# A change to a kernel

A Trainium2 kernel in raw Bass. Each change is traced through the code before it is run; then its result is given, and at the end why.

## The inputs

From the reference program:

~~~python
kernel_name = 'mk_flamingo_gated_d2_seqx_r4_f5c8e8'
~~~

The reference program's inputs, by name, type and shape:

~~~text
x: float32 [4, 512, 256]
ctx_1024: float32 [4, 512, 256]
mask_BxS2_bk1: bool [4, 512]
mask_SxS2_fk1: float32 [512, 512]
g_xattn: float32 [2]
g_ffn: float32 [2]
L0_xattn_relative_bias: float32 [1, 16, 512, 512]
L0_xattn_Wq: float32 [256, 256]
L0_xattn_bq: float32 [256]
L0_xattn_Wk: float32 [256, 256]
L0_xattn_bk: float32 [256]
L0_xattn_Wv: float32 [256, 256]
L0_xattn_bv: float32 [256]
L0_xattn_Wo: float32 [256, 256]
L0_xattn_bo: float32 [256]
L0_ffn_Wp1: float32 [256, 128]
L0_ffn_bp1: float32 [128]
L0_ffn_Wp2: float32 [128, 8]
L0_ffn_bp2: float32 [8]
L0_ffn_W1: float32 [8, 256, 512]
L0_ffn_b1: float32 [8, 512]
L0_ffn_W2: float32 [8, 512, 256]
L0_ffn_b2: float32 [8, 256]
L0_ffn_Wo: float32 [256, 256]
L0_ffn_bo: float32 [256]
L1_xattn_Wq: float32 [256, 256]
L1_xattn_bq: float32 [256]
L1_xattn_Wk: float32 [256, 256]
L1_xattn_bk: float32 [256]
L1_xattn_Wv: float32 [256, 256]
L1_xattn_bv: float32 [256]
L1_xattn_Wo: float32 [256, 256]
L1_xattn_bo: float32 [256]
L1_ffn_gate_w: float32 [8, 256]
L1_ffn_experts_gate_up: float32 [8, 704, 256]
L1_ffn_experts_down: float32 [8, 256, 352]
L1_ffn_shared_gate_w: float32 [704, 256]
L1_ffn_shared_up_w: float32 [704, 256]
L1_ffn_shared_down_w: float32 [256, 704]
L1_ffn_shared_expert_gate_w: float32 [1, 256]
~~~

## The kernel

This version passes the check below. Parts that the changes do not touch are left out, as marked.

~~~python
from contextlib import ExitStack
import concourse.bass as bass
from concourse import mybir
ALU = mybir.AluOpType
ACT = mybir.ActivationFunctionType
F32 = mybir.dt.float32
BF16 = mybir.dt.bfloat16
U32 = mybir.dt.uint32
U8 = mybir.dt.uint8
I32 = mybir.dt.int32
P = 128
HP = P // 2
B, S, D = 4, 512, 256
H, DH = 16, 16
N = B * S
DC = D // P
TT = N // P
QT = S // P
E0, F0, NAV = 8, 512, 128
E1, I1, SI = 8, 352, 704
GW = P // B
HG = 4
VW = 32
SCALE = 1.0 / DH ** 0.5
# ... lines 25 to 33 stand in the diff
SLOT_TILES = -(-(2 * TT + E1 - 1) // 4) * 4
USED_TILES = 2 * TT + E1 - 1
LAST_STEP = USED_TILES - (SLOT_TILES - 4)
TAIL = SI - 5 * P
UP_COLS = 5 * P + 2 * TAIL
SHARED_COLS = [[(0, 0, 0, I1), (I1, 1, 0, 3 * P - I1), (UP_COLS, 0, I1, I1), (UP_COLS + I1, 1, I1, 3 * P - I1)],
# ... lines 40 to 46 left out
def load_context(eng, w, a, layer, ld):
    L = f"L{layer}_xattn_"
    eng.dma_start(w.qk[:, 1, :, :], a[L + "Wk"].rearrange("(c p) n -> p c n", p=P)).then_inc(ld.k, 16)
    eng.dma_start(w.bqk[:, 1, :], a[L + "bk"]).then_inc(ld.k, 16)
    for b in range(B):
        eng.dma_start(w.cT[:, :, b * S:(b + 1) * S],
                      a["ctxT"].rearrange("(c p) n -> p c n", p=P)[:, :, b * S:(b + 1) * S]).then_inc(ld.ctx[b], 16)
def load_rest(eng, sb, w, at, a, layer, ld):
    L = f"L{layer}_xattn_"
    if layer == 0:
        eng.dma_start(w.m8[:, :], a["keymask"]).then_inc(ld.mask, 16)
        eng.dma_start(sb.rawg[:, 0:2], a["g_xattn"].partition_broadcast(P)).then_inc(ld.gates, 16)
        eng.dma_start(sb.rawg[:, 2:4], a["g_ffn"].partition_broadcast(P)).then_inc(ld.gates, 16)
    eng.dma_start(w.bqk[:, 0, :], a[L + "bq"]).then_inc(ld.q, 16)
    eng.dma_start(w.bv[:, :], a[L + "bv"].partition_broadcast(P)).then_inc(ld.v, 16)
    if layer == 0:
        for b in range(B):
            eng.dma_start(sb.x[:, QT * b:QT * (b + 1), :], a["x"][b].rearrange("(t p) d -> p t d", p=P)
                          ).then_inc(ld.x[b], 16)
    eng.dma_start(w.v[:, :, :], a[L + "Wv"].rearrange("(c p) n -> p c n", p=P)).then_inc(ld.v, 16)
    eng.dma_start(w.qk[:, 0, :, :], a[L + "Wq"].rearrange("(c p) n -> p c n", p=P)).then_inc(ld.q, 16)
    eng.dma_start(w.bo[:, :], a[L + "bo"].partition_broadcast(P)).then_inc(ld.o, 16)
    eng.dma_start(w.o[:, :, :], a[L + "Wo"].rearrange("(c p) n -> p c n", p=P)).then_inc(ld.o, 16)
    if layer == 0:
        for j in range(2):
            load_bias(eng, at, a["bias"], 0, j)
    else:
        eng.dma_start(at.bias[:, 0, :, :], a["mask"].rearrange("(t p) k -> p t k", p=P)).then_inc(ld.mask, 16)
def load_bias(eng, at, bias_dram, hg, j):
    src = bias_dram.rearrange("(g j) (t p) k -> g j p t k", j=HG, p=P)
# ... lines 77 to 92 stand in the diff
    consts, gates_ready, q_scaled = sem(tag + "consts"), sem(tag + "gates_ready"), sem(tag + "q_scaled")
    stats_done, mv_done, var_ready = sem(tag + "stats_done"), sem(tag + "mv_done"), sem(tag + "var_ready")
    std_ready, rstd_ready = sem(tag + "std_ready"), sem(tag + "rstd_ready")
    norm_done, turned, xT_kept = sem(tag + "norm_done"), sem(tag + "turned"), sem(tag + "xT_kept")
    proj_done, head_done = sem(tag + "proj_done"), sem(tag + "head_done")
    rest_done, mid_done, low_done = sem(tag + "rest_done"), sem(tag + "mid_done"), sem(tag + "low_done")
    stored = [sem(tag + f"stored{i}") for i in range(PARTS)]
    NK = DC * B
    at.stored, at.loaded_ahead = stored, 1
    at.next_stored = [(stored[DC], 48), (stored[(NK + 1) % PARTS], 48 * ((NK + 1) // PARTS + 1))]
# ... lines 103 to 105 left out
    def place(n):
# ... lines 107 to 109 left out
    def part_rows(n, part):
        which, mo, b = place(n)
        return dram.qk[which, mo * H // 2:(mo + 1) * H // 2, part if which else 2 - part, :, b * S:(b + 1) * S]
    with nc.Block() as block:
        @block.sync
        def _(sp):
            if layer == 0:
                load_rest(sp, sb, w, at, a, layer, ld)
                sp.wait_ge(mask_kept, 1)
                sp.dma_start(dram.keymask, w.mf[:, :]).then_inc(mask_stored, 16)
            for n in range(NT):
                if n == NK + B:
                    sp.wait_ge(stored[0], 48 * (NK // PARTS + 1))
                    if layer == 0:
                        sp.wait_ge(mask_stored, 16)
                        sp.wait_ge(consts, 3)
                    load_qk(sp, at, dram, layer == 0, 0, 0)
                sp.wait_ge(mid_done, n + 1)
                sp.dma_start(part_rows(n, 1), sb.parts[:, n % PARTS, 1, :]).then_inc(stored[n % PARTS], 16)
                sp.wait_ge(low_done, n + 1)
                sp.dma_start(part_rows(n, 2), sb.parts[:, n % PARTS, 2, :]).then_inc(stored[n % PARTS], 16)
            sp.wait_ge(ld.o, 32)
        @block.gpsimd
        def _(pool):
            if layer == 0:
                nc.gpsimd.memset(sb.ident[:, :], 0.0).then_inc(consts, 1)
                pool.wait_ge(consts, 1)
# ... lines 137 to 143 stand in the diff
            nc.gpsimd.memset(at.vq[:, :, :, :, :], 0.0).then_inc(consts, 1)
            pool.wait_ge(consts, 4)
            nc.gpsimd.memset(at.vq[:, :, :, :, DH:DH + 1], 1.0).then_inc(consts, 1)
            pool.wait_ge(consts, 5)
            for n in range(NT):
                pool.wait_ge(mid_done, n + 1)
                if n >= PARTS:
                    pool.wait_ge(stored[n % PARTS], 48 * (n // PARTS))
                nc.gpsimd.tensor_tensor(sb.parts[:, n % PARTS, 2, :], sb.rest[:, n % 4, :], sb.parts[:, n % PARTS, 1, :],
                                        ALU.subtract).then_inc(low_done, 1)
        @block.tensor
        def _(pe):
# ... lines 156 to 167 left out
            def turn(g):
# ... lines 169 to 179 left out
                last.then_inc(turned, 1)
            def project(n):
                which, mo, b = place(n)
                if which == 0:
# ... lines 184 to 188 left out
                src = w.cT if which else sb.xT
                for c in range(DC):
                    last = nc.tensor.matmul(sb.ps[:, n % 4, :], w.qk[:, which, c, mo * P:(mo + 1) * P],
                                            src[:, c, b * S:(b + 1) * S], start=(c == 0), stop=(c == DC - 1))
# ... lines 193 to 198 left out
            pe.wait_ge(consts, 2)
# ... lines 200 to 211 left out
        def _(act):
            if layer == 0:
# ... lines 214 to 216 left out
                act.wait_ge(consts, 2)
            nc.scalar.activation(sb.warm[:, 0:1], sb.ident[:, 0:1], ACT.Sqrt)
            def head(n):
                which, mo, b = place(n)
                act.wait_ge(proj_done, n + 1)
                if n >= PARTS:
                    act.wait_ge(stored[n % PARTS], 48 * (n // PARTS))
                nc.scalar.activation(sb.parts[:, n % PARTS, 0, :], sb.ps[:, n % 4, :], ACT.Identity,
                                     bias=w.bqk[:, which, mo:mo + 1]).then_inc(head_done, 1)
                act.wait_ge(head_done, n + 1)
                act.dma_start(part_rows(n, 0), sb.parts[:, n % PARTS, 0, :]).then_inc(stored[n % PARTS], 16)
            def keep_x(g):
                act.wait_ge(turned, g + 1)
# ... lines 230 to 244 left out
            for n in range(NK + 2, NT):
                head(n)
                if layer == 0 and n == NT - 1:
                    load_bias(act, at, a["bias"], 0, 2)
            nc.scalar.activation(sb.warm[:, 1:2], sb.ident[:, 0:1], ACT.Exp)
        @block.vector
        def _(dve):
            def cut_parts(n):
                which, mo, b = place(n)
# ... lines 254 to 256 left out
                nc.vector.scalar_tensor_tensor(sb.rest[:, n % 4, :], sb.ps[:, n % 4, :], w.bqk[:, which, mo:mo + 1],
                                               sb.parts[:, n % PARTS, 0, :], ALU.add, ALU.subtract).then_inc(rest_done, 1)
                dve.wait_ge(rest_done, n + 1)
                if n >= PARTS:
                    dve.wait_ge(stored[n % PARTS], 48 * (n // PARTS))
                nc.vector.tensor_copy(sb.parts[:, n % PARTS, 1, :], sb.rest[:, n % 4, :]).then_inc(mid_done, 1)
            def keep_v(v):
                dve.wait_ge(v_done, v + 1)
                nc.vector.tensor_tensor(
                    sb.v[:, 2 * v:2 * v + 2, :], sb.ps[:, 4 + v % 4, :].rearrange("p (a d) -> p a d", a=2),
                    w.bv[:, :].unsqueeze(1).to_broadcast([P, 2, D]), ALU.add).then_inc(v_copied, 1)
# ... lines 268 to 272 left out
            def normalise(b):
                for t in range(QT * b, QT * b + QT):
                    nc.vector.tensor_scalar(sb.tok[:, t, 0:D], sb.x[:, t, :], sb.mv[:, t, 0:1], sb.rstd[:, t:t + 1],
                                            ALU.subtract, ALU.mult).then_inc(norm_done, 1)
# ... lines 277 to 287 left out
            nc.vector.tensor_scalar(sb.rstd[:, :], sb.mv[:, :, 1], EPS, None, ALU.add).then_inc(var_ready, 1)
            if layer == 0:
                dve.wait_ge(ld.mask, 16)
                nc.vector.tensor_scalar(w.mf[:, :], w.m8[:, :].bitcast(U8), 1.0, -NEG, ALU.subtract, ALU.mult).then_inc(mask_kept, 1)
# ... lines 292 to 295 left out
            nc.vector.tensor_scalar(w.qk[:, 0, :, :], w.qk[:, 0, :, :], SCALE, None, ALU.mult).then_inc(q_scaled, 1)
# ... lines 297 to 313 left out
            if layer == 1:
                dve.wait_ge(ld.mask, 16)
                nc.vector.tensor_scalar(at.bias[:, 0, :, :], at.bias[:, 0, :, :], MASK_C, None, ALU.mult)
            dve.wait_ge(ld.o, 32)
            nc.vector.tensor_scalar(w.bo[:, :], w.bo[:, :], sb.gates[:, layer:layer + 1], None, ALU.mult)
            for v in range(NV // 2, NV):
# ... lines 320 to 327 stand in the diff
    less_max = sem(tag + "less_max")
    pool_less_max = sem(tag + "pool_less_max")
    turned = sem(tag + "turned")
    exp0, exp1 = sem(tag + "exp0"), sem(tag + "exp1")
    v_ready = sem(tag + "v_ready")
    av_done = sem(tag + "av_done")
    out_kept = sem(tag + "out_kept")
# ... lines 335 to 341 stand in the diff
        for hg in range(GROUPS):
# ... lines 343 to 363 stand in the diff
        @block.sync
        def _(sp):
            def zero_slots(hg):
                sp.wait_ge(at.zeros_ready, 2)
                rows = slice(hg * SLOT_TILES // GROUPS, (hg + 1) * SLOT_TILES // GROUPS)
                dst = dram.xs.rearrange("(r p) d -> p r d", p=P)[:, rows, :]
                sp.dma_start(dst[:, :, 0:D], sb.zeros[:, :].unsqueeze(1).to_broadcast([P, SLOT_TILES // GROUPS, D])
                             ).then_inc(zeroed, 16)
                sp.dma_start(dst[:, :, D:DW], sb.spare[:, rows, :].bitcast(F32)).then_inc(zeroed, 16)
            def body(hg, first, last):
                for parts_stored, count in at.next_stored if first else ():
# ... lines 375 to 408 stand in the diff
                    for qt in range(QT):
                        for r in range(2):
                            rows, col = slice(r * HP, (r + 1) * HP), (kt % 2 * QT + qt) * HP
                            last = nc.tensor.transpose(sb.ps[:, 2 + kt // 2 * 2 + r, col:col + HP],
                                                       at.s[m % 4][rows, qt, kt * P:(kt + 1) * P],
                                                       sb.ident[rows, rows])
                    if kt % 2 == 1:
                        last.then_inc(turned, 1)
            def values(hg, b, kt):
                pe.wait_ge(exp1 if kt >= 2 else exp0, hg * M + HG * b + HG + 1)
# ... lines 419 to 421 left out
                for j in range(HG):
# ... lines 423 to 428 left out
            def turn_out(hg, b):
                pe.wait_ge(out_kept, hg * B + b + 2)
                place = out_place[hg * B + b]
                pe.wait_ge(*ring[place - 3])
                for qt in range(QT):
# ... lines 434 to 454 stand in the diff
                        values(hg, B - 1, kt)
                    turn_out(hg, B - 1)
            groups(pe, body)
        @block.vector
# ... lines 459 to 477 stand in the diff
                dve.wait_ge(out_turned, hg * B + b + 2)
                dve.wait_ge(out_done, hg * B + b + 1)
                nc.vector.reciprocal(at.rsum[:, :, :], turned_out(hg, b)[:, :, :, DH]).then_inc(sums_ready, 1)
            def normalise(hg, b):
                dve.wait_ge(sums_ready, hg * B + b + 1)
                dst = sb.tok[:, b * QT:(b + 1) * QT, 0:D].rearrange("p t (g f) -> p g t f", g=GROUPS)
                nc.vector.tensor_tensor(
# ... lines 485 to 503 stand in the diff
                    invert_sums(hg, B - 1)
                    normalise(hg, B - 1)
            groups(dve, body)
        @block.scalar
        def _(act):
# ... lines 509 to 519 stand in the diff
                nc.scalar.activation(at.pT[:, slot(m // HG, m % HG), 2 * half:2 * half + 2, :],
                                     sb.ps[:, 2 + 2 * half:4 + 2 * half, :], ACT.Exp).then_inc(done, 1)
            def keep_out(hg, b):
                act.wait_ge(av_done, hg * B + b + 1 + 2)
                act.wait_ge(out_turned, hg * B + b + 1)
# ... lines 525 to 531 stand in the diff
                for m in range(M):
                    b, j = m // HG, m % HG
# ... lines 534 to 544 stand in the diff
        @block.gpsimd
        def _(pool):
# ... lines 547 to 572 stand in the diff
    bias_added, proj_done, added = sem(tag + "bias_added"), sem(tag + "proj_done"), sem(tag + "added")
    stats_done, mv_done, var_ready = sem(tag + "stats_done"), sem(tag + "mv_done"), sem(tag + "var_ready")
    std_ready, rstd_ready = sem(tag + "std_ready"), sem(tag + "rstd_ready")
    norm_done, turned, xT_kept = sem(tag + "norm_done"), sem(tag + "turned"), sem(tag + "xT_kept")
    router_loaded = sem(tag + "router_loaded")
    gw_padded, gated, gate_kept = sem(tag + "gw_padded"), sem(tag + "gated"), sem(tag + "gate_kept")
# ... lines 579 to 582 left out
    with nc.Block() as block:
        @block.sync
        def _(sp):
# ... lines 586 to 588 left out
        def _(pe):
# ... lines 590 to 599 left out
            def turn_normed(g):
# ... lines 601 to 605 left out
                turn(g, 2 * (g % 2)).then_inc(turned, 1)
# ... lines 607 to 653 left out
        def _(pool):
            nc.gpsimd.memset(m.gw[:, :, E1 + 1:GW], 0.0).then_inc(gw_padded, 1)
            for g in range(QT):
                xs = tile_of(sb.x, g)
                nc.gpsimd.tensor_tensor(xs, xs, w.bo[:, :].unsqueeze(1).to_broadcast([P, B, D]),
                                        ALU.add).then_inc(bias_added, 1)
        @block.scalar
        def _(act):
# ... lines 662 to 670 left out
            def keep_normed(g):
                act.wait_ge(turned, g + 1)
# ... lines 673 to 688 left out
        def _(dve):
            def add(g):
                dve.wait_ge(bias_added, g + 1)
                for v in range(2):
                    dve.wait_ge(proj_done, 2 * g + v + 1)
                    xs = tile_of(sb.x, g)[:, 2 * v:2 * v + 2, :]
                    nc.vector.scalar_tensor_tensor(xs, sb.ps[:, 4 + 2 * (g % 2) + v, :].rearrange("p (a d) -> p a d", a=2), w.gate, xs,
                                                   ALU.mult, ALU.add).then_inc(added, 1)
            def statistics(g):
# ... lines 698 to 705 left out
                nc.vector.tensor_scalar(sb.rstd[:, B * g:B * (g + 1)], sb.mv[:, B * g:B * (g + 1), 1], EPS, None,
                                        ALU.add).then_inc(var_ready, 1)
            def normalise(g):
# ... lines 709 to 712 left out
                for b in range(B):
                    k = B * g + b
                    nc.vector.tensor_scalar(tile_of(sb.tok, g)[:, b, 0:D], tile_of(sb.x, g)[:, b, :], sb.mv[:, k, 0:1],
                                            sb.rstd[:, k:k + 1], ALU.subtract, ALU.mult).then_inc(norm_done, 1)
# ... lines 717 to 722 left out
def middle_phase(nc, sem, sb, w, at, a, dram, f, ld, stored, cleared, tag):
    turned, kept = sem(tag + "turned"), sem(tag + "kept")
# ... lines 725 to 734 left out
    hid_scaled, hid_added, consts = sem(tag + "hid_scaled"), sem(tag + "hid_added"), sem(tag + "consts")
# ... lines 736 to 743 left out
        after = [key[2 * b], key[2 * b + 1]] + (query[b - 1] if b else []) + (query[b] if b == B - 1 else [])
# ... lines 745 to 758 left out
    def part_rows(use, part):
        which, b, mo = use
        slot = part if which == "k" else 2 - part
        return dram.qk[1 if which == "k" else 0, mo * H // 2:(mo + 1) * H // 2, slot, :, b * S:(b + 1) * S]
    def bias_of(use):
        which = 1 if use[0] == "k" else 0
        return w.bqk[:, which, use[2]:use[2] + 1]
    with nc.Block() as block:
        @block.sync
        def _(sp):
# ... lines 769 to 773 left out
            L = "L1_xattn_"
            sp.dma_start(w.v[:, :, :], a[L + "Wv"].rearrange("(c p) n -> p c n", p=P)).then_inc(ld.v, 16)
            sp.dma_start(w.bv[:, :], a[L + "bv"].partition_broadcast(P)).then_inc(ld.v, 16)
            for b in range(B):
                sp.dma_start(w.cT[:, :, b * S:(b + 1) * S],
                             a["ctxT"].rearrange("(c p) n -> p c n", p=P)[:, :, b * S:(b + 1) * S]).then_inc(ld.ctx[b], 16)
            sp.dma_start(f.wo[:, :, :], a["L0_ffn_Wo"].rearrange("(c p) n -> p c n", p=P)).then_inc(rest_loaded, 16)
            for which, name, loaded in ((1, "k", ld.k), (0, "q", ld.q)):
                sp.dma_start(w.qk[:, which, :, :], a[L + "W" + name].rearrange("(c p) n -> p c n", p=P)).then_inc(loaded, 16)
                sp.dma_start(w.bqk[:, which, :], a[L + "b" + name]).then_inc(loaded, 16)
# ... lines 784 to 789 left out
            def store(m):
                slot = sb.parts[:, m % PARTS, :, :]
                sp.wait_ge(mid_done, m + 1)
                sp.dma_start(part_rows(cuts[m], 1), slot[:, 1, :]).then_inc(stored[m % PARTS], 16)
                sp.wait_ge(low_done, m + 1)
                sp.dma_start(part_rows(cuts[m], 2), slot[:, 2, :]).then_inc(stored[m % PARTS], 16)
# ... lines 796 to 803 left out
            sp.dma_start(at.bias[:, 0, :, :], a["mask"].rearrange("(t p) k -> p t k", p=P)).then_inc(ld.mask, 16)
# ... lines 805 to 808 left out
            for m in range(2, len(cuts)):
                for b in range(2):
                    if m == cuts.index(query[b][0]) + 4:
                        for use in (key[2 * b], query[b][0]):
                            k = cuts.index(use)
                            sp.wait_ge(stored[k % PARTS], 48 * (k // PARTS + 1))
# ... lines 815 to 818 left out
        def _(pool):
# ... lines 820 to 849 left out
        def _(pe):
# ... lines 851 to 908 left out
            def project(use):
                take_u(use)
                which, b, mo = use
# ... lines 912 to 917 left out
                src = w.cT if which == "k" else sb.xT
# ... lines 919 to 994 left out
        def _(act):
# ... lines 996 to 999 left out
            def root(k):
                rows = slice(QT * (k % B), QT * (k % B + 1))
# ... lines 1002 to 1006 left out
            def gelu(b, mo):
# ... lines 1008 to 1010 left out
                nc.scalar.activation(f.h[:, b % 2, mo, :], sb.ps[:, u_bank(ups[b][mo]), :], ACT.Gelu,
                                     bias=f.b1[:, b % 2, mo:mo + 1]).then_inc(gelu_done, 1)
            def head(use):
# ... lines 1014 to 1017 left out
                nc.scalar.activation(sb.parts[:, m % PARTS, 0, :], sb.ps[:, u_bank(use), :], ACT.Identity,
                                     bias=bias_of(use)).then_inc(head_done, 1)
# ... lines 1020 to 1058 left out
        def _(dve):
# ... lines 1060 to 1175 left out
    for dst, src in ((f.w1, args["L0_ffn_W1"]), (f.w2, args["L0_ffn_W2"])):
        sp.dma_start(dst[:, b % 2, :, :], src[bass.ds(e, 1), :, :].rearrange("e (c p) f -> (e p) c f", p=P)
                     ).then_inc(routed[b % 2], 16)
    for dst, src in ((f.b1, args["L0_ffn_b1"]), (f.b2, args["L0_ffn_b2"])):
        sp.dma_start(dst[:, b % 2, :], src[bass.ds(e, 1), :, :].rearrange("e p c -> (e p) c")
                     ).then_inc(routed[b % 2], 16)
def mixture_phase(nc, sem, sb, m, args, scr, zeroed, out):
# ... lines 1183 to 1208 left out
    out_done = sem("out_done")
# ... lines 1210 to 1221 left out
    def tiles(eng, body):
# ... lines 1223 to 1228 left out
    with nc.Block() as block:
        @block.sync
        def _(sp):
# ... lines 1232 to 1262 left out
        def _(pool):
# ... lines 1264 to 1322 left out
            for b in range(B):
                pool.wait_ge(y_loaded[b], 16 * 2)
                rows = slice(QT * b, QT * (b + 1))
# ... lines 1326 to 1328 left out
        def _(pe):
# ... lines 1330 to 1437 left out
        def _(act):
# ... lines 1439 to 1443 left out
            def shared_silu(blocks):
                for half, b in blocks:
                    for i in range(SC):
# ... lines 1447 to 1450 left out
                        src = slice(0, TAIL) if joint(half, i) else slice(0, P)
# ... lines 1452 to 1480 left out
        def _(dve):
# ... lines 1482 to 1490 left out
            def gating():
# ... lines 1492 to 1516 left out
                nc.vector.tensor_tensor(m.hot[:, 2, :, :], m.hot[:, 0, :, :], m.hot[:, 1, :, :], ALU.add).then_inc(hot_ready, 1)
# ... lines 1518 to 1552 left out
            def shared_prod(half, b, ready=0):
                for i in range(SC):
                    k, g, rows = shared_tile(half, b, i), half * B + b, shared_rows(half, i)
# ... lines 1556 to 1559 left out
                    nc.vector.tensor_tensor(hidden(half, b, i)[rows], m.g[rows, k % 2, :],
                                            sb.ps[rows, bank, :], ALU.mult).then_inc(s_prod, 1)
                    if i < ready:
                        expert_add(i)
            def shared_add(half, b):
                for q in range(QT):
                    t = b * QT + q
                    dve.wait_ge(s_down, half * TT + t + 1)
                    nc.vector.scalar_tensor_tensor(sb.x[:, t, :], sb.ps[:, down_bank(half, b, q), 0:D], m.w[:, 2, t:t + 1],
                                                   sb.x[:, t, :], ALU.mult, ALU.add).then_inc(x_added, 1)
            def expert_add(b):
                dve.wait_ge(x_added, b * QT + QT)
                dve.wait_ge(y_summed, b + 1)
                rows = slice(QT * b, QT * (b + 1))
                nc.vector.tensor_tensor(sb.x[:, rows, :], sb.x[:, rows, :], m.yg[1][:, rows, :],
                                        ALU.add).then_inc(y_added, 1)
# ... lines 1576 to 1594 left out
            def body(it, first, last):
                for u in range(step_tiles(last)):
# ... lines 1597 to 1599 left out
                    elif not first:
# ... lines 1601 to 1603 left out
            tiles(dve, body)
# ... lines 1605 to 1616 left out
def build(nc, a, out):
    ctx = ExitStack()
    with ctx:
        names = [0]
        layer_sems, used = [ctx.enter_context(ExitStack())], []
        def sem(name):
            used.append(layer_sems[0].enter_context(nc.semaphore(name)))
            return used[-1]
        def buffers(stack):
            def made(name, shape, dt):
                names[0] += 1
                return stack.enter_context(nc.sbuf_tensor(f"{name}_{names[0]}", shape, dt))
            return made
        def dram(name, shape, dt):
            return nc.dram_tensor(name, shape, dt, kind="Internal").ap()
        sb, buf = Names(), buffers(ctx)
        sb.x = buf("x", [P, TT, D], F32)
        sb.tok = buf("tok", [P, TT, DW], F32)
        sb.xT = buf("xT", [P, DC, N], F32)
        sb.ident = buf("ident", [P, P], F32)
        sb.stats = buf("stats", [P, TT, 6], F32)
        sb.mv = buf("mv", [P, TT, 2], F32)
        sb.std = buf("std", [P, TT], F32)
        sb.rstd = buf("rstd", [P, TT], F32)
        sb.gates = buf("gates", [P, 4], F32)
        sb.rawg = buf("rawg", [P, 4], F32)
        sb.gate03 = buf("gate03", [P, 1], F32)
        sb.warm = buf("warm", [P, 2], F32)
        sb.zeros = buf("zeros", [P, D], F32)
        sb.spare = buf("spare", [P, SLOT_TILES, DW - D], I32)
        sb.ps = ctx.enter_context(nc.psum_tensor("ps", [P, 8, 512], F32))
# ... lines 1648 to 1651 left out
        scratch.keymask = dram("keymask_scratch", [B, S], BF16)
        scratch.xs = dram("slots_in", [SLOT_TILES * P, DW], F32)
        scratch.ys = dram("slots_out", [2 * N + SLOT_TILES * P, D], F32)
        scratch.qk = [dram(f"qk_scratch{i}", [2, H, 3, DH, N], BF16) for i in range(2)]
        def input_loads(layer):
            ld, made = Names(), lambda name: ctx.enter_context(nc.semaphore(f"L{layer}_{name}_loaded"))
            ld.k, ld.v, ld.q, ld.o, ld.mask, ld.gates = [made(s) for s in ("k", "v", "q", "o", "mask", "gates")]
            ld.x, ld.ctx = [made(f"x{b}") for b in range(B)], [made(f"ctx{b}") for b in range(B)]
            return ld
# ... lines 1661 to 1668 stand in the diff
            aw.v = made("v", [P, DC, D], F32)
            aw.bqk = made("bqk", [P, 2, DC], F32)
            aw.bv = made("bv", [P, D], F32)
            aw.cT = made("cT", [P, DC, N], F32)
            sb.rest = made("rest", [P, 4, S], F32)
            sb.parts = made("parts", [P, PARTS, 3, S], BF16)
            aw.m8 = made("m8", [B, S // 4], U32)
            aw.mf = made("mf", [B, S], BF16)
        mem, pm, at = ExitStack(), ExitStack(), Names()
# ... lines 1678 to 1680 left out
        for layer in range(2):
            if layer == 0:
                at.qk_loaded = [sem(f"qk_loaded{i}") for i in range(2)]
            at.bias_loaded = [sem(f"bias_loaded{j}") for j in range(HG)]
            dr = Names()
            dr.qk, dr.keymask, dr.xs = scratch.qk[layer], scratch.keymask, scratch.xs
# ... lines 1687 to 1689 left out
            with ExitStack() as am:
                buf = buffers(am)
                s01 = buf("s", [P, 2, QT, S], F32)
                at.s = [s01[:, i, :, :] for i in range(2)] + [
                    sb.xT[:, i, :].rearrange("p (t k) -> p t k", t=QT) for i in range(2)]
                at.pT = buf("pT", [P, 2 * HG - 1, QT, S], F32)
                at.oT = buf("oT", [P, S], F32)
                at.nmax = buf("nmax", [P, 4, QT], F32)
                at.rsum = buf("rsum", [P, QT, HG], F32)
                zeroed = sem("zeroed") if layer == 1 else None
                attention_phase(nc, sem, sb, at, dr, a["bias"] if layer == 0 else None, zeroed, f"a{layer}_")
# ... lines 1701 to 1707 left out
            with ExitStack() as fm:
                if layer == 0:
# ... lines 1710 to 1724 left out
                    f.h = buf("h", [P, 2, F0 // P, S], F32)
                    f.rT = buf("rT", [P, DC, S], F32)
# ... lines 1727 to 1729 left out
                    next_dr.qk = scratch.qk[1]
                    stored = [ctx.enter_context(nc.semaphore(f"L1_stored{i}")) for i in range(PARTS)]
                    at.qk_loaded = [ctx.enter_context(nc.semaphore(f"L1_qk_loaded{i}")) for i in range(2)]
# ... lines 1733 to 1735 left out
                    middle_phase(nc, sem, sb, aw, at, a, next_dr, f, ld, stored, cleared, "m_")
                    first_layer.close()
                    at.stored, at.loaded_ahead, at.next_stored = stored, 2, []
# ... lines 1739 to 1760 left out
                    m.tiles = buf("tiles", [P, E1], F32)
# ... lines 1762 to 1790 left out
    for half in range(2):
# ... lines 1792 to 1794 left out
    for place, h, src, n in SHARED_COLS[half]:
# ... lines 1796 to 1798 left out
    for chunk, row, h, src, n in SHARED_ROWS[half]:
# ... lines 1800 to 1843 left out
~~~

## The check

Each version is built for the chip and then run in the instruction-level simulator with its race detector on. The run must end, and the outputs must be finite and agree with the reference within bounds. A version can fail by a data race, a semaphore race, a deadlock, NaN or inf, wrong values, a read of memory that it has not written, or a refusal by the build. The simulator fills memory that was never written with NaN and refuses most reads of bytes that still belong to an earlier tile.

## Change 1, to the kernel above

~~~diff
--- before.py
+++ after.py
@@ -25,9 +25,11 @@
 DW = D + 4
 EPS = 1e-5
 NEG = -1.0e30
+ACT_FIRST, ACT_PLAIN, ACT_EXTRA, EXTRA_HEAD = (0, 1), (0,), (0, 2), 2
 MASK_C = -1000000000.0
-RUNS = [(0, 3), (3, 2), (5, 1)]
-KS = DH * 6
+PASSES = 2
+RUNS = [(0, 0, 3), (1, 0, 2), (1, 2 * DH, 1)]
+KS = 2 * DH
 PARTS = 8
 STORED = 48 * (4 * B // PARTS)
 EARLY = 2
@@ -77,16 +79,19 @@
     eng.dma_start(at.bias[:, j, :, :], src[bass.ds(hg, 1), j, :, :, :].rearrange("g p t k -> (g p) t k")
                   ).then_inc(at.bias_loaded[j], 16)
 def load_qk(eng, at, dram, per_head_bias, hg, b):
-    for start, count in RUNS:
-        rows = slice(start * DH, (start + count) * DH)
-        for which, dst, first in ((0, at.qs, 3 - count), (1, at.ks, 0)):
-            src = dram.qk[which, :, first:first + count, :, b * S:(b + 1) * S].rearrange(
-                "(g j) s d t -> g (s d) j t", j=HG)
-            eng.dma_start(dst[rows, b % 2, :, :], src[bass.ds(hg, 1)].rearrange("g p j t -> (g p) j t")
-                          ).then_inc(at.qk_loaded[b % 2], 16)
-    if per_head_bias:
-        eng.dma_start(at.ks[KS:KS + 1, b % 2, :, :],
-                      dram.keymask[b:b + 1, :].unsqueeze(1).to_broadcast([1, HG, S])
+    for pas, row, count in RUNS:
+        row += 1 if per_head_bias and row == KS else 0
+        for half in range(2):
+            rows = slice(half * HP + row, half * HP + row + count * DH)
+            for which, dst, first in ((0, at.qs, 3 - count), (1, at.ks, 0)):
+                src = dram.qk[which, :, first:first + count, :, b * S:(b + 1) * S].rearrange(
+                    "(g j h) s d t -> g h (s d) j t", j=HG // 2, h=2)
+                eng.dma_start(dst[rows, b % 2, pas, :, :],
+                              src[bass.ds(hg, 1), half].rearrange("g p j t -> (g p) j t")
+                              ).then_inc(at.qk_loaded[b % 2], 16)
+    for half in range(2 if per_head_bias else 0):
+        eng.dma_start(at.ks[half * HP + KS:half * HP + KS + 1, b % 2, PASSES - 1, :, :],
+                      dram.keymask[b:b + 1, :].unsqueeze(1).to_broadcast([1, HG // 2, S])
                       ).then_inc(at.qk_loaded[b % 2], 16)
 def projection_phase(nc, sem, sb, w, at, a, dram, layer, ld, tag):
     mask_kept, mask_stored = sem(tag + "mask_kept"), sem(tag + "mask_stored")
@@ -137,7 +142,10 @@
                 nc.gpsimd.affine_select(out=sb.ident[:, :], in_=sb.ident[:, :], compare_op=ALU.not_equal, fill=1.0,
                                         base=0, pattern=[[-1, P]], channel_multiplier=1).then_inc(consts, 1)
                 pool.wait_ge(consts, 2)
-                nc.gpsimd.memset(at.qs[KS:KS + 1, :, :, :], 1.0).then_inc(consts, 1)
+                for half in range(2):
+                    ones = at.qs[half * HP + KS:half * HP + KS + 1, :, PASSES - 1, :, :]
+                    fill = nc.gpsimd.memset(ones, 1.0)
+                fill.then_inc(consts, 1)
                 pool.wait_ge(consts, 3)
             else:
                 pool.nop().then_inc(consts, 3)
@@ -320,8 +328,8 @@
                 keep_v(v)
 def attention_phase(nc, sem, sb, at, dram, bias_dram, zeroed, tag):
     per_head_bias = bias_dram is not None
-    K = KS + 1 if per_head_bias else KS
-    LOADS = 2 * len(RUNS) + (1 if per_head_bias else 0)
+    KEPT = [3 * DH, 3 * DH + 1 if per_head_bias else 3 * DH]
+    LOADS = 4 * len(RUNS) + (2 if per_head_bias else 0)
     qk_loaded, bias_loaded = at.qk_loaded, at.bias_loaded
     scores_done = sem(tag + "scores_done")
     biased = sem(tag + "biased")
@@ -335,7 +343,6 @@
     out_turned = sem(tag + "out_turned")
     sums_ready = sem(tag + "sums_ready")
     out_done = sem(tag + "out_done")
-    granted = sem(tag + "granted")
     GROUPS = H // HG
     M = HG * B
     def groups(eng, body):
@@ -343,21 +350,42 @@
             body(hg, hg == 0, hg == GROUPS - 1)
     def before(hg, b):
         return (hg, b - 1) if b else (hg - 1, B - 1)
-    ring = []
-    for u in range(GROUPS * M * QT):
-        ring.append((biased, u + 1 + 2))
-        g, at_tile = divmod(u - 9, 16)
-        if at_tile == 0 and g >= 2:
-            ring.append((out_done, g - 2 + 1 + 1))
-    ring += [(out_done, GROUPS * B - 1 + 1), (out_done, GROUPS * B + 1)]
-    tile_place = [i for i, (read, _) in enumerate(ring) if read is biased]
-    out_place = [i for i, (read, _) in enumerate(ring) if read is out_done]
+    HEADS = GROUPS * M
+    AHEAD = 10
+    order = [(n, k) for n in range(2) for k in range(QT)]
+    order += [(n + i, k) for n in range(2, HEADS, 2) for k in range(QT) for i in range(2)]
+    at_order = {tile: u for u, tile in enumerate(order)}
     def act_tiles(n):
-        return 2 if n < 2 else 1
-    def less_by_act(n):
-        return sum(act_tiles(i) for i in range(n + 1))
+        return ACT_FIRST if n < 2 else ACT_EXTRA if n % HG == EXTRA_HEAD else ACT_PLAIN
+    def pool_tiles(n):
+        tiles = order[4 * n:4 * n + 8]
+        return [(i, k) for i, k in tiles if k not in act_tiles(i)]
+    act_upto, pool_upto = {}, {}
+    for n in range(HEADS):
+        act_upto[n] = sum(len(act_tiles(i)) for i in range(n + 1))
+    pool_order = [tile for n in range(0, HEADS, 2) for tile in pool_tiles(n)]
+    for place, (n, k) in enumerate(pool_order):
+        pool_upto[n] = place + 1
+    ring, tile_place, out_place = [], [], []
+    def ring_tiles(count):
+        for u in range(len(tile_place), min(len(tile_place) + count, len(order))):
+            tile_place.append(len(ring))
+            ring.append((biased, u + 1 + 2))
+    def ring_out():
+        out_place.append(len(ring))
+        ring.append((out_done, len(out_place) + 1))
+    ring_tiles(AHEAD)
+    for n in range(HEADS):
+        ring_tiles(2)
+        if n % HG == 0 and n >= 2 * HG:
+            ring_out()
+        ring_tiles(2)
+    ring_out()
+    ring_out()
     def ring_bank(place):
         return (0, 1, 7)[place % 3]
+    def tiles_issued(n):
+        return AHEAD + 4 * n
     def slot(b, j):
         return j + HG * (b % 2) if j < HG - 1 else j
     with nc.Block() as block:
@@ -375,34 +403,41 @@
                     sp.wait_ge(parts_stored, count)
                 for b in range(at.loaded_ahead if first else 1, B):
                     sp.wait_ge(scores_done, (hg * 4 + b) * 16 + 16)
+                    for i in range(PARTS) if first and b == 2 else ():
+                        sp.wait_ge(at.stored[i], STORED)
                     load_qk(sp, at, dram, per_head_bias, hg, b)
-                    for i in range(PARTS) if first and b == 1 else ():
-                        sp.wait_ge(at.stored[i], STORED)
                     if zeroed is not None and b == 2:
                         zero_slots(hg)
                 if not last:
                     sp.wait_ge(scores_done, (hg * 4 + 4) * 16 + 16)
                     load_qk(sp, at, dram, per_head_bias, hg + 1, 0)
                     for j in range(HG if per_head_bias else 0):
-                        sp.wait_ge(biased, hg * 64 + 4 * (M - HG + j) + 4 + 2)
+                        sp.wait_ge(biased, at_order[hg * M + M - HG + j, QT - 1] + 1 + 2)
                         load_bias(sp, at, bias_dram, hg + 1, j)
             groups(sp, body)
         @block.tensor
         def _(pe):
             pe.nop().then_inc(scores_done, 32)
-            def scores(hg, m, qts):
-                b, j = m % M // HG, m % HG
-                for qt in qts:
-                    if j == 0 and qt == 0:
-                        pe.wait_ge(qk_loaded[b % 2], (hg * 2 + (m // HG) // 2 + 1) * (16 * LOADS))
-                    place = tile_place[hg * 64 + 4 * m + qt]
-                    if place >= 3:
-                        pe.wait_ge(*ring[place - 3])
-                    nc.tensor.matmul(sb.ps[:, ring_bank(place), :], at.qs[0:K, b % 2, j, qt * P:(qt + 1) * P],
-                                     at.ks[0:K, b % 2, j, :], start=True, stop=True).then_inc(scores_done, 1)
+            def scores(u):
+                for pas in range(PASSES):
+                    for n, k in order[u:u + 2]:
+                        hg, b, j = n // M, n % M // HG, n % HG
+                        place = tile_place[at_order[n, k]]
+                        if pas == 0:
+                            if j == 0 and k == 0:
+                                pe.wait_ge(qk_loaded[b % 2], (hg * 2 + b // 2 + 1) * (16 * LOADS))
+                            if place >= 3:
+                                pe.wait_ge(*ring[place - 3])
+                        rows = slice(j % 2 * HP, j % 2 * HP + KEPT[pas])
+                        last = nc.tensor.matmul(sb.ps[:, ring_bank(place), :],
+                                                at.qs[rows, b % 2, pas, j // 2, k * P:(k + 1) * P],
+                                                at.ks[rows, b % 2, pas, j // 2, :],
+                                                start=(pas == 0), stop=(pas == PASSES - 1))
+                        if pas == PASSES - 1:
+                            last.then_inc(scores_done, 1)
             def turn(hg, m):
-                pe.wait_ge(less_max, less_by_act(hg * M + m))
-                pe.wait_ge(pool_less_max, QT * (hg * M + m + 1) - less_by_act(hg * M + m))
+                pe.wait_ge(less_max, act_upto[hg * M + m])
+                pe.wait_ge(pool_less_max, pool_upto[hg * M + m])
                 for kt in range(QT):
                     if kt % 2 == 0:
                         pe.wait_ge(exp1 if kt else exp0, hg * M + m + 1)
@@ -434,21 +469,21 @@
                     last = nc.tensor.transpose(sb.ps[:, ring_bank(place), qt * P:(qt + 1) * P], at.oT[:, qt * P:(qt + 1) * P],
                                                sb.ident[:, :])
                 last.then_inc(out_turned, 1)
-            scores(0, 0, range(QT))
-            scores(0, 1, range(QT))
+            for u in range(0, AHEAD, 2):
+                scores(u)
             def body(hg, first, last):
                 for m in range(M):
                     b, j = m // HG, m % HG
-                    ahead = not (last and m + 2 >= M)
+                    u = tiles_issued(hg * M + m)
                     if not (first and b == 0):
                         values(*before(hg, b), j)
-                    if ahead:
-                        scores(hg, m + 2, (0, 1))
+                    if u < len(order):
+                        scores(u)
                     if j == 0 and not (first and b < 2):
                         turn_out(*before(*before(hg, b)))
                     turn(hg, m)
-                    if ahead:
-                        scores(hg, m + 2, (2, 3))
+                    if u + 2 < len(order):
+                        scores(u + 2)
                 if last:
                     turn_out(hg, B - 2)
                     for kt in range(QT):
@@ -459,19 +494,17 @@
         def _(dve):
             dve.nop().then_inc(biased, 2)
             dve.nop().then_inc(out_done, 1)
-            def add_bias(hg, m, qts):
-                b, j = m % M // HG, m % HG
-                for qt in qts:
-                    u = 4 * m + qt + 1
-                    if per_head_bias and b == 0 and qt == 0:
-                        dve.wait_ge(bias_loaded[j], (hg + (m // M + 1)) * 16)
-                    dve.wait_ge(scores_done, hg * 64 + (u + 32))
-                    if qt == 0:
-                        dve.wait_ge(turned, (hg * M + m) * 2 + 2)
-                    dve.sem_inc(granted, 1)
-                    nc.vector.tensor_tensor_reduce(
-                        at.s[m % 4][:, qt, :], sb.ps[:, ring_bank(tile_place[u - 1 + hg * 64]), :], at.bias[:, j if per_head_bias else 0, qt, :],
-                        -1.0, 3.0e38, ALU.add, ALU.min, at.nmax[:, m % 4, qt:qt + 1]).then_inc(biased, 1)
+            def add_bias(u):
+                n, k = order[u]
+                hg, b, j = n // M, n % M // HG, n % HG
+                if per_head_bias and b == 0 and k == 0:
+                    dve.wait_ge(bias_loaded[j], (hg + 1) * 16)
+                dve.wait_ge(scores_done, u + 1 + 32)
+                if k == 0:
+                    dve.wait_ge(turned, n * 2 + 2)
+                nc.vector.tensor_tensor_reduce(
+                    at.s[n % 4][:, k, :], sb.ps[:, ring_bank(tile_place[u]), :], at.bias[:, j if per_head_bias else 0, k, :],
+                    -1.0, 3.0e38, ALU.add, ALU.min, at.nmax[:, n % 4, k:k + 1]).then_inc(biased, 1)
             def turned_out(hg, b):
                 return sb.ps[:, ring_bank(out_place[hg * B + b]), :].rearrange("p (t j w) -> p t j w", t=QT, j=HG)
             def invert_sums(hg, b):
@@ -485,19 +518,19 @@
                     dst[:, bass.ds(hg, 1), :, :].rearrange("p g t (j d) -> p (g t) j d", j=HG),
                     turned_out(hg, b)[:, :, :, 0:DH], at.rsum[:, :, :].unsqueeze(3).to_broadcast([P, QT, HG, DH]),
                     ALU.mult).then_inc(out_done, 1)
-            add_bias(0, 0, range(QT))
-            add_bias(0, 1, range(QT))
+            for u in range(AHEAD):
+                add_bias(u)
             def body(hg, first, last):
                 for m in range(M):
                     b, j = m // HG, m % HG
-                    ahead = not (last and m + 2 >= M)
-                    if ahead:
-                        add_bias(hg, m + 2, (0, 1))
+                    u = tiles_issued(hg * M + m)
+                    for i in range(2) if u < len(order) else ():
+                        add_bias(u + i)
                     if j == 0 and not (first and b < 2):
                         invert_sums(*before(*before(hg, b)))
                         normalise(*before(*before(hg, b)))
-                    if ahead:
-                        add_bias(hg, m + 2, (2, 3))
+                    for i in range(2, 4) if u + 2 < len(order) else ():
+                        add_bias(u + i)
                 if last:
                     invert_sums(hg, B - 2)
                     normalise(hg, B - 2)
@@ -509,11 +542,11 @@
             act.nop().then_inc(exp0, 1)
             act.nop().then_inc(exp1, 1)
             act.nop().then_inc(out_kept, 1)
-            def subtract_max(hg, m, qts):
-                for qt in qts:
-                    act.wait_ge(biased, hg * 64 + 4 * m + qt + 1 + 2)
-                    s = at.s[m % 4][:, qt, :]
-                    nc.scalar.activation(s, s, ACT.Identity, bias=at.nmax[:, m % 4, qt:qt + 1],
+            def subtract_max(n):
+                for k in act_tiles(n):
+                    act.wait_ge(biased, at_order[n, k] + 1 + 2)
+                    s = at.s[n % 4][:, k, :]
+                    nc.scalar.activation(s, s, ACT.Identity, bias=at.nmax[:, n % 4, k:k + 1],
                                          scale=-1.0).then_inc(less_max, 1)
             def exps(hg, m, half, done):
                 act.wait_ge(turned, (hg * M + m) * 2 + half + 1 + 8)
@@ -525,7 +558,7 @@
                 nc.scalar.activation(at.oT[:, :], sb.ps[:, 6, :], ACT.Copy).then_inc(out_kept, 1)
             if per_head_bias:
                 load_bias(act, at, bias_dram, 0, 3)
-            subtract_max(0, 0, range(act_tiles(0)))
+            subtract_max(0)
             for i in range(PARTS):
                 act.wait_ge(at.stored[i], STORED)
             def body(hg, first, last):
@@ -534,11 +567,11 @@
                     if j == 3 and not (first and b == 0):
                         keep_out(*before(hg, b))
                     if first and m == 0:
-                        subtract_max(0, 1, range(act_tiles(1)))
+                        subtract_max(1)
                     exps(hg, m, 0, exp0)
                     exps(hg, m, 1, exp1)
                     if not (last and m + 2 >= M):
-                        subtract_max(hg, m + 2, (0,))
+                        subtract_max(hg * M + m + 2)
                 if last:
                     keep_out(hg, B - 1)
             groups(act, body)
@@ -547,26 +580,27 @@
             pool.nop().then_inc(turned, 8)
             pool.nop().then_inc(av_done, 2)
             pool.nop().then_inc(out_turned, 1)
-            def subtract_max(hg, m, qts):
-                for qt in qts:
-                    pool.wait_ge(biased, hg * 64 + 4 * m + qt + 1 + 2)
-                    s = at.s[m % 4][:, qt, :]
-                    nc.gpsimd.tensor_tensor(s, at.nmax[:, m % 4, qt:qt + 1].to_broadcast([P, S]), s,
-                                            ALU.subtract).then_inc(pool_less_max, 1)
+            def subtract_max(n, k):
+                pool.wait_ge(biased, at_order[n, k] + 1 + 2)
+                s = at.s[n % 4][:, k, :]
+                nc.gpsimd.tensor_tensor(s, at.nmax[:, n % 4, k:k + 1].to_broadcast([P, S]), s,
+                                        ALU.subtract).then_inc(pool_less_max, 1)
             def keep_values(hg, b):
                 pool.wait_ge(av_done, hg * B + b + 1)
                 src = sb.v[:, b * QT:(b + 1) * QT, :].rearrange("p t (g f) -> p g t f", g=GROUPS)
                 nc.gpsimd.tensor_copy(
                     at.vq[:, b % 2, :, :, 0:DH],
                     src[:, bass.ds(hg, 1), :, :].rearrange("p g t (j d) -> p (g t) j d", j=HG)).then_inc(v_ready, 1)
-            for m in range(2):
-                subtract_max(0, m, range(act_tiles(m), QT))
+            for n, k in pool_tiles(0):
+                subtract_max(n, k)
             def body(hg, first, last):
                 for m in range(M):
                     if m % HG == 1:
                         keep_values(hg, m // HG)
-                    if not (last and m + 2 >= M):
-                        subtract_max(hg, m + 2, (1, 2, 3))
+                    n = (hg * M + m) // 2 * 2 + 2
+                    for i, (head, k) in enumerate(pool_tiles(n) if n < HEADS else ()):
+                        if (i < 3) == (m % 2 == 0):
+                            subtract_max(head, k)
             groups(pool, body)
 def output_phase(nc, sem, sb, w, tag, args, m):
     tok_turned, tok_kept = sem(tag + "tok_turned"), sem(tag + "tok_kept")
@@ -1661,8 +1695,8 @@
         def attention_buffers(layer, at, made):
             sb.v = made("v", [P, TT, D], F32)
             at.bias = made("bias", [P, HG if layer == 0 else 1, QT, S], F32)
-            at.qs = made("qs", [P, 2, HG, S], BF16)
-            at.ks = made("ks", [P, 2, HG, S], BF16)
+            at.qs = made("qs", [P, 2, PASSES, HG // 2, S], BF16)
+            at.ks = made("ks", [P, 2, PASSES, HG // 2, S], BF16)
             at.vq = made("vq", [P, 2, QT, HG, VW], F32)
         def projection_buffers(made):
             aw.qk = made("qk", [P, 2, DC, D], F32)
~~~

### Trace

1. Hunks in order.
 - Constants: `PASSES`, `RUNS` as (pass, row, count), `KS = 32`, `ACT_*` sets.
 - `load_qk`: two partition halves, pass index, a mask row per half.
 - Ones memset: two rows.
 - Attention set-up: `KEPT`, `LOADS`, `granted` removed, `order`, `ring`, the `*_upto` tables.
 - SP: the `at.stored` wait is moved; the bias reload threshold changes.
 - PE: `scores(u)` in pairs and two passes. `turn` thresholds change.
 - DVE, ACT and Pool: loops indexed by the global tile.
 - `qs`/`ks` reshaped.

2. Shapes. The old tile takes 2·4·512·2 = 8192 B per partition; the new `[P, 2, 2, 2, S]` takes 8192 B, so space is unchanged. The source `"(g j h) s d t -> g h (s d) j t"` gives head = 4g + 2j + h. The matmul uses `j % 2 * HP` and `j // 2`, which agrees. Destination `dst[rows, b % 2, pas, :, :]` is [count·16, 2, 512], like the source.

3. Are all contracted rows written? Pass 0 covers rows 0–47 and `KEPT[0]` = 48. Pass 1 with per-head bias: run (1,0,2) gives 0–31, run (1,32,1) moves to 33–48, and row 32 holds ones in `qs` and the key mask in `ks`; `KEPT[1]` = 49. In layer 1 the rows are 0–47 with `KEPT[1]` = 48. The other half is the same from 64. The products stay low/mid/high × high/mid/low, mid/high × high/mid and high × high, because `3 - count` and 0 are kept. Every row is written and correctly paired.

4. Ones memset. Starts are partitions 32 and 96, both quadrant starts. Only the second memset increments `consts`. Does that cover the first? The Trainium skill's GPSIMD page says each core takes its share of N+1 after its share of N, and that an instruction completes only when all eight cores signal. Thus the second's completion implies the first's share is finished on each core. The first `load_qk` follows `sp.wait_ge(consts, 3)`, and PE follows `qk_loaded`.

5. `LOADS`: 3 runs × 2 halves × 2 tensors = 12, plus 2 masks = 14 for layer 0; 12 for layer 1. PE waits `(hg * 2 + b // 2 + 1) * (16 * LOADS)` at j = 0, k = 0, the first tile of a batch in `order`. The reload of the same slot waits `scores_done` at (4hg+b)·16+16; less the initial 32, that is (4hg+b−1)·16 tiles. Pairs never straddle a batch, so these are exactly all tiles through batch b−2. No later load can fill an earlier count.

6. SP's `at.stored` wait now precedes the load of b = 2 instead of following b = 1. In layer 0 nothing but the `scores_done` wait lay between, so the effect is equal. Layer 1 starts at b = 2 and gains this wait; ACT waits the same `STORED` value on the same semaphores, so it demands no new count. Batch 1 is still guarded by `next_stored`.

7. `order`: heads 0 and 1 fill indices 0–7; then (2,0),(3,0),(2,1),(3,1)… For even n ≥ 2, (n,k) is at 4n+2k and (n+1,k) at 4n+2k+1. PE front: u = 0,2,4,6,8, ten tiles. Step n issues 10+4n and 12+4n. Step 60 issues 250–253; step 61 issues 254 and 255 and skips 256; later steps issue none. DVE has identical guards.

8. Ring. Construction: ten, then per head two, possibly an output, two. The code issues `scores(u)`, `turn_out` when j = 0 and the batch is at least 2, then `scores(u + 2)`: the same order. Outputs: 14 plus two at the end = 16. A pair occupies adjacent places, hence different banks among 0, 1, 7. From place 3 on, each first-pass matmul waits `ring[place - 3]`, the prior reader of that bank.

9. Two accumulation groups are open together; can `start` of one clear the other? The Trainium skill's PSUM page limits clearing to the bank and quadrants written; the banks differ. It also forbids two row tiles in one bank at once: rows 0 and 64 go to different banks, and reuse of a bank waits for the read. Starts 0 and 64 with 48 or 49 rows are legal tile positions.

10. `s` reuse. DVE waits `turned` 2n+2 at k = 0; with initial 8 this means heads through n−4 are turned. Could the interleaving deadlock? Step 1 issues (4,0),(5,0) as 16,17 after `turn(1)`; DVE's tile 17 needs head 1 turned, already issued. For odd n, `scores(u + 2)` is (n+3,0),(n+4,0), needing heads n−1 and n. `turn(n)` comes first, so no cycle. `nmax` slots are read before the same turn.

11. ACT. `act_upto`: 2, 4, 6, 7, 8, 9, 11… ACT issues `subtract_max` in head order. The extra tile for head n+2, n ≡ 0 mod 4, is index 4n+12; PE issues it directly after `turn(n)`, which asks nothing of that ACT call. Head 62 needs 252, issued at step 60. Front: tiles 0, 1, then 4, 5, all prelude. The load of bias 3 is issued before the first ACT wait, so DVE's tile 9 can proceed.

12. Pool. Heads 0,1: (0,2),(0,3),(1,2),(1,3); `pool_upto` 2 and 4. Heads 2,3: (2,1),(3,1),(3,2),(2,3),(3,3), splitting three and two; `pool_upto[2]` = 8, `[3]` = 9. Heads 4,5 give six. Step 0's last wait is tile 13, issued after `turn(0)`; step 1's is tile 15, issued before `turn(1)`. `turn(2)` needs eight, done in step 1. `keep_values` at step 1 needs `av_done` 1 against initial 2. A middle trip, step 2: first three end at tile 20, issued after `turn(2)`, which needs none of them. The final pair starts at 62, done in steps 60 and 61, tile 255 issued at 61; then n = 64 is skipped. Every tile is subtracted once, by ACT or Pool.

13. DVE outputs. At j = 0 after tiles u, u+1, `invert_sums` waits `out_turned`; PE's `turn_out` waits place−3, which is tile u−1, already biased. `out_done` threshold index+2 matches initial 1. The closing two outputs follow the same table.

14. Bias reload waits for `at_order[...]` of (12+j, 3): thresholds for tiles 54, 55, 62, 63 of group 0, the last readers of each j. DVE reaches 63 without the next group's bias.

15. `granted` was only incremented in the removed line; the printed code shows no wait on it. The other waits of `add_bias` survive. The body of `values` is partly left out and its printed wait is unchanged.

16. Weighing. No fault follows from the printed lines. The riskiest access is the paired two-row-tile accumulation in the ring banks, closed by `pe.wait_ge(*ring[place - 3])` together with adjacent places having distinct banks. The forecast is a pass, with residual risk in unseen users of the load counts.

Verdict before the run: it passes the check (chance of passing: 87 in 100).

### Result

The version passed the check.

## Why change 1 passed

A near version failed with a data race:

~~~text
RaceCondition: Single-core race (core 0)
READ(qk_scratch1) without proper synchronization with prior op WRITE(qk_scratch1) that updates L1_stored4 to 64, but this READ only waited on L1_stored4 >= 48. Both are SDMA packets (numbered per (queue, engine) ring, over the whole run, in the order their producers registered them): prior is packets on HWDGE queue of Activation (qActDynamicHW) engines 0,1,2,3,4,5,6,7 (#36 on engine 0); current is packets on HWDGE queue of SP (qSPDynamicHW) engines 0,1,2,3,4,5,6,7,8,9,10,11,12,13,14,15 (#375 on engine 0): different DMA queues, and nothing but a waited semaphore orders packets across queues. Re [cut]
[cut]
~~~

From that version to this one:

~~~diff
--- before.py
+++ after.py
@@ -404,7 +404,7 @@
                 for b in range(at.loaded_ahead if first else 1, B):
                     sp.wait_ge(scores_done, (hg * 4 + b) * 16 + 16)
+                    for i in range(PARTS) if first and b == 2 else ():
+                        sp.wait_ge(at.stored[i], STORED)
                     load_qk(sp, at, dram, per_head_bias, hg, b)
-                    for i in range(PARTS) if first and b == 1 else ():
-                        sp.wait_ge(at.stored[i], STORED)
                     if zeroed is not None and b == 2:
                         zero_slots(hg)
~~~

The weakest place is layer 1's load of batch 2. There `at.loaded_ahead` is 2, so the first group's loop begins at `b = 2`. The near version waits `if first and b == 1`, after the load; in layer 1 that line never runs. Its SP then reads `qk_scratch1` having waited only `L1_stored4 >= 48`, likely from the middle phase's `48 * (k // PARTS + 1)`, while an Activation-queue store takes the semaphore to 64. `STORED` is 96. This version waits for 96 on all eight semaphores at `b == 2`, before `load_qk`.

The misplaced wait also stood in the kernel before the change, which passed. There SP's `scores_done` wait, 48 less the initial 32, needed 16 tiles. The last two, `scores(hg, m + 2, (2, 3))` at m = 1, followed `turn(0, 1)`, which needs `exp0` at 2: head 0's exps, which ACT issues after its own `STORED` waits. With `AHEAD = 10`, tiles 14 and 15 are issued before `turn(0, 1)`. `turn(0, 0)` needs only the initial `exp0` and `exp1`, and `subtract_max(0)` precedes ACT's waits, so the indirect order is gone.

The deciding rule is the message's: only a waited semaphore orders packets across queues. The DMA page agrees that the completion semaphore gives the order.

On a chip. No chip run of this version is shown, and a pass in the simulator leaves that open.

The trace in hindsight. The forecast was right, but step 6 closed the deciding place too lightly. It saw "Layer 1 starts at b = 2 and gains this wait", without asking what had protected that load before or that `AHEAD` removes it; step 16 named the ring banks as the riskiest access instead.

Step 6 is false for layer 1 in "Batch 1 is still guarded by `next_stored`": `at.next_stored` is `[]` there, and batch 1 is loaded ahead, before attention. The other recounted steps hold: 14 and 12 loads, 16 outputs, tiles 250 to 255, bias tiles 54, 55, 62 and 63.

The pass settles, for the simulator, the paired two-pass accumulation, the ring order and the load counts. Step 15 left part of `values` unseen.

To carry over. When a change issues work further ahead, recheck each load that was ordered only through another engine's wait, and run the loop from its real first index in every layer to see that the load's own wait executes before it.
